# A change to a kernel

A Trainium2 kernel in raw Bass. Each change is traced through the code before it is run; then its result is given, and at the end why.

## The inputs

The reference program's inputs, by name, type and shape:

~~~text
L0_attn_x: float32 [1, 2048, 128]
L0_attn_Wqkv: float32 [128, 384]
L0_attn_bqkv: float32 [384]
L0_attn_Wout: float32 [128, 128]
L0_attn_bout: float32 [128]
L0_ffn_fast_b: float32 [16, 16]
L0_ffn_w_fc: float32 [512, 128]
L0_ffn_w_proj: float32 [128, 512]
L0_ffn_u: float32 [512, 16]
L0_ffn_v: float32 [16, 128]
L0_ffn_gate: float32 []
L1_attn_Wq: float32 [128, 128]
L1_attn_Wk: float32 [128, 128]
L1_attn_Wv: float32 [128, 128]
L1_attn_Wo: float32 [128, 128]
L1_ffn_wq: float32 [128, 128]
L1_ffn_wk: float32 [128, 128]
L1_ffn_wv: float32 [128, 128]
L1_ffn_wo: float32 [128, 128]
L1_ffn_w_router: float32 [128, 8]
L1_ffn_wg: float32 [8, 128, 384]
L1_ffn_wu: float32 [8, 128, 384]
L1_ffn_wd: float32 [8, 384, 128]
L1_ffn_g1: float32 [128]
L1_ffn_g2: float32 [128]
~~~

## The kernel

This version passes the check below. Parts that the changes do not touch are left out, as marked.

~~~python
from contextlib import ExitStack
import numpy as np
import concourse.bass as bass
from concourse import mybir
P = 128
S = 2048
T = S // P
H, D = 16, 8
HQ = 4
NQ = H // HQ
CH = 512
NC = S // CH
TC = CH // P
E = 8
# ... lines 15 to 18 left out
STACK = 8 * D
KROWS = 96
Q_PARTS = (0, 1, 2, 0, 1, 2, 0, 1)
K_PARTS = (0, 0, 0, 1, 1, 1, 2, 2)
SM_SCALE = float(1.0 / np.sqrt(D))
# ... lines 24 to 51 left out
READ = 58
# ... lines 53 to 55 left out
    _, cq, _, i, kc = UNITS[u]
# ... lines 57 to 84 left out
def first_bank(u, alone):
# ... lines 86 to 88 left out
class Chain:
    def __init__(self, eng, sem):
        self.eng, self.sem, self.n = eng, sem, 0
    def then(self, ins):
        self.n += 1
        ins.then_inc(self.sem, 1)
        self.eng.wait_ge(self.sem, self.n)
class Core:
    def __init__(self, nc, ctx):
        self.nc, self.ctx = nc, ctx
    def sb(self, name, shape, dt=F32):
        return self.ctx.enter_context(self.nc.sbuf_tensor(name, shape, dt))
    def sem(self, name):
        return self.ctx.enter_context(self.nc.semaphore(name))
    def dram(self, name, shape, dt):
        return self.nc.dram_tensor(name, shape, dt, kind="Internal").ap()
def fresh(eng, value, most):
    if value is None or isinstance(value, int):
        return value
    with eng.register() as reg:
        eng.reg_mov(reg, value)
        return eng.snap(reg, min_val=0, max_val=most)
# ... lines 111 to 116 stand in the diff
        @block.sync
        def _(sp):
            for dst, src in pairs[0::2]:
                sp.dma_start(dst, src).then_inc(landed, 16)
            sp.wait_ge(landed, 16 * len(pairs))
        @block.scalar
        def _(act):
            for dst, src in pairs[1::2]:
                act.dma_start(dst, src).then_inc(landed, 16)
def begin(nc, core, ps, c, x, others, weights, wo, wo_rows, w_fc, w_proj, fbT, v, uT, gate, fcT, projT):
    ident = c["ident"]
    G = F0 // P
    sums = core.sb("f0_sums", [P, G + 1])
    scale = core.sb("f0_scale", [P, G + 1])
# ... lines 131 to 134 left out
    w_landed, landed, wo_zeroed = core.sem("w_landed"), core.sem("landed"), core.sem("wo_zeroed")
    made, chain, tern_made, small = core.sem("const_made"), core.sem("f0_chain"), core.sem("f0_made"), core.sem("f0_small")
    turned, m1_moved, lowrank = core.sem("f0_turned"), core.sem("f0_m1_moved"), core.sem("f0_lowrank")
# ... lines 138 to 142 left out
        def _(sp):
            for dst, src in weights[0::2]:
                sp.dma_start(dst, src).then_inc(w_landed, 16)
            for dst, src in others[0::2]:
                sp.dma_start(dst, src).then_inc(landed, 16)
            sp.wait_ge(wo_zeroed, 1)
            for dst, src in wo_rows:
                sp.dma_start(dst, src).then_inc(landed, 16)
            sp.wait_ge(landed, 16 * (len(others) + len(wo_rows)))
            sp.wait_ge(w_landed, 16 * len(weights))
        @block.scalar
        def _(act):
            for dst, src in weights[1::2]:
                act.dma_start(dst, src).then_inc(w_landed, 16)
            for dst, src in others[1::2]:
                act.dma_start(dst, src).then_inc(landed, 16)
# ... lines 159 to 205 left out
        def _(pe):
            pe.wait_ge(w_landed, 16 * len(weights))
            pe.matmul(ps[0:RANK, 2, 0:P], fbT[:], v[:], start=True, stop=True).then_inc(small, 1)
            pe.wait_ge(made, 2)
            for y in range(2):
                pe.wait_ge(tern_made, y + 1)
                for g in range(G):
                    ins = pe.transpose(ps[:, y, g * P:(g + 1) * P], tern[:, y, g, :], ident[:])
                ins.then_inc(turned, 1)
            pe.wait_ge(m1_moved, 1)
            pe.matmul(ps[:, 3, :], m1[:], uT[:], start=True, stop=True).then_inc(lowrank, 1)
def norm_transpose(nc, core, ps, ident, tag, src, tok, cols, rms_gain=None, eps=1e-5):
    st = core.sb(f"{tag}_st", [P, T, 6])
    mv = core.sb(f"{tag}_mv", [P, T, 2])
    var = core.sb(f"{tag}_var", [P, T])
    root = core.sb(f"{tag}_root", [P, T])
    rstd = core.sb(f"{tag}_rstd", [P, T])
    chain = core.sem(f"{tag}_chain")
    var_ready, root_ready = core.sem(f"{tag}_var"), core.sem(f"{tag}_root")
    tok_ready, transposed, moved = core.sem(f"{tag}_tok"), core.sem(f"{tag}_tr"), core.sem(f"{tag}_moved")
    with nc.Block() as block:
# ... lines 227 to 251 left out
        def _(act):
            act.wait_ge(var_ready, 1)
            act.activation(root[:], var[:], ACT.Sqrt).then_inc(root_ready, 1)
            for n in range(NC):
                act.wait_ge(transposed, n + 1)
                act.copy(cols[:, n * CH:(n + 1) * CH], ps[:, n, :]).then_inc(moved, 1)
        @block.tensor
        def _(pe):
            for t in range(T):
                pe.wait_ge(tok_ready, t + 1)
                ins = pe.transpose(ps[:, t // TC, (t % TC) * P:(t % TC + 1) * P], tok[:, t, :], ident[:])
                if t % TC == TC - 1:
                    ins.then_inc(transposed, 1)
def split_parts(dve, ch, src, parts, rest):
    ch.then(dve.tensor_copy(parts[:, 0, :], src))
    ch.then(dve.tensor_tensor(rest, src, parts[:, 0, :], ALU.subtract))
    ch.then(dve.tensor_copy(parts[:, 1, :], rest))
    ch.then(dve.tensor_tensor(rest, rest, parts[:, 1, :], ALU.subtract))
    return dve.tensor_copy(parts[:, 2, :], rest)
def project_values(pe, ps, cols, wv, ready):
    for n in range(NC):
        for i in range(TC):
# ... lines 274 to 280 stand in the diff
    parts = core.sb("p0_parts", [P, 2, 3, S], BF16)
    biask = core.sb("p0_biask", [P, 1])
    relu = core.sb("ffn0_relu", [P, 2, G, CH])
    mm, moved, chain, v_ready, v_moved, kb, split, stored = (
        core.sem(f"p0_{n}") for n in ("mm", "moved", "chain", "v_ready", "v_moved", "kb", "split", "stored"))
    up, relued, squared, down, added, biased = (
        core.sem(f"ffn0_{n}") for n in ("up", "relued", "squared", "down", "added", "biased"))
    with nc.Block() as block:
        @block.tensor
        def _(pe):
            for x in range(2):
                for n in range(NC):
                    if x:
                        pe.wait_ge(moved, n + 1)
                    pe.matmul(ps[:, n, :], wqkv[:, x * P:(x + 1) * P], cols[:, n * CH:(n + 1) * CH],
                              start=True, stop=True).then_inc(mm, 1)
            project_values(pe, ps, cols, wqkv[:, 2 * P:3 * P], v_ready)
            for n in range(NC + 1):
# ... lines 299 to 306 left out
                if n:
# ... lines 308 to 313 left out
                    for i in range(TC):
                        for g in range(G):
                            ins = pe.matmul(ps[:, 4 + m % 2, i * P:(i + 1) * P], relu[:, m % 2, g, i * P:(i + 1) * P],
# ... lines 317 to 319 left out
        def _(act):
            act.wait_ge(kb, 1)
            for x in range(2):
                for n in range(NC):
                    act.wait_ge(mm, x * NC + n + 1)
                    act.activation(flat[:, x, n * CH:(n + 1) * CH], ps[:, n, :], ACT.Identity,
                                   bias=(biask[:] if x else bias[:, 0:1]),
                                   scale=(SM_SCALE if x else 1.0)).then_inc(moved, 1)
            for n in range(NC):
                if n >= 2:
                    act.wait_ge(down, n - 1)
                for g in range(G):
                    act.wait_ge(up, n * G + g + 1)
                    act.activation(relu[:, n % 2, g, :], ps[:, g, :], ACT.Relu).then_inc(relued, 1)
        @block.vector
        def _(dve):
# ... lines 336 to 339 left out
            dve.wait_ge(moved, NC)
            split_parts(dve, ch, flat[:, 0, :], parts[:, 0], rest[:]).then_inc(split, 1)
            for n in range(NC):
                dve.wait_ge(v_ready, n + 1)
                dve.tensor_tensor(values[:, n * TC:(n + 1) * TC, :],
                                  ps[:, 4 + n, :].rearrange("p (a b) -> p a b", a=TC),
                                  bias_v[:].rearrange("p (o b) -> p o b", o=1).to_broadcast([P, TC, P]), ALU.add
                                  ).then_inc(v_moved, 1)
            dve.wait_ge(biased, 1)
            for n in range(NC + 1):
                if n < NC:
                    dve.wait_ge(relued, (n + 1) * G)
                    dve.tensor_tensor(relu[:, n % 2], relu[:, n % 2], relu[:, n % 2], ALU.mult).then_inc(squared, 1)
                if n == 1:
                    dve.wait_ge(moved, 2 * NC)
                    split_parts(dve, ch, flat[:, 1, :], parts[:, 1], rest[:]).then_inc(split, 1)
                if n:
                    m = n - 1
                    sl = slice(m * TC, (m + 1) * TC)
                    dve.wait_ge(down, n)
                    dve.tensor_tensor(acc[:, sl, :], ps[:, 4 + m % 2, :].rearrange("p (a b) -> p a b", a=TC),
# ... lines 361 to 425 stand in the diff
    RC = HQ * TC
    part_max = core.sb(f"{tag}_pmax", [P, NC, RC, NC])
    neg_max = core.sb(f"{tag}_nmax", [P, NC, RC])
    max_parts = core.sb(f"{tag}_mparts", [P, NC, 2, RC], BF16)
    max_rows = core.sb(f"{tag}_mrows", [2 * RC, NC, P], BF16)
    dens = core.sb(f"{tag}_dens", [P, HQ * S // P])
    rdens = core.sb(f"{tag}_rdens", [P, HQ * S // P])
    rrows = core.sb(f"{tag}_rrows", [P, S])
    nothing = core.sb(f"{tag}_nothing", [P, 8])
    qs2 = qs[:].rearrange("p a h t -> p (a h t)")
    ks2 = ks[:].rearrange("p a h t -> p (a h t)")
    ctx2 = ctxu[:].rearrange("p a t -> p (a t)")
    QB = HQ * S
    max_dram, den_dram, rden_dram = scratch
    prepared, ticks, ticks_pool = core.sem(f"{tag}_prepared"), core.sem(f"{tag}_ticks"), core.sem(f"{tag}_ticks_pool")
    with nc.Block() as block:
        @block.vector
        def _(dve):
            dve.memset(part_max[:], FLOOR)
            dve.memset(ctxu[:, 0, :], 1.0)
# ... lines 446 to 452 stand in the diff
    neg_ready = core.sem(f"{tag}_neg_ready")
    chain = core.sem(f"{tag}_chain")
    rows_ready = core.sem(f"{tag}_rows_ready")
# ... lines 456 to 461 left out
    ctx_moved = core.sem(f"{tag}_ctx_moved")
# ... lines 463 to 465 left out
    last_scaled, projected = core.sem(f"{tag}_last_scaled"), core.sem(f"{tag}_projected")
    B0, O0 = 3, 7
    with nc.Block() as block:
# ... lines 469 to 482 stand in the diff
                             max_rows[:, cq, :]).then_inc(max_stored, 16)
                sp.wait_ge(max_stored, j * 16 * NC + 16 * (NC + cq + 1))
                sp.dma_start(qs[STACK:STACK + 2, bass.ds(buf, 1), :, cq * CH:(cq + 1) * CH],
                             max_dram[bass.ds(j, 1), cq].rearrange("o (a g i) q -> a o g (i q)", a=2, g=HQ)
                             ).then_inc(max_loaded[cq % 2], 16)
            def normalise(j):
                sp.wait_ge(ctx_moved, j * NC + 1)
                sp.dma_start(den_dram[bass.ds(j, 1)].rearrange("o g t -> (o g) t"),
                             ctx2[D:P:32, bass.ds(j * S, S)]).then_inc(den_out, 16)
# ... lines 492 to 499 left out
                for g in range(HQ):
                    sp.dma_start(rrows[32 * g:32 * g + 32, :],
                                 rden_dram[bass.ds(j, 1), g, :].to_broadcast([32, S])).then_inc(rden_in, 16)
            def body(j, ahead):
                maxima(j, j % 2, 1)
                if ahead:
                    sp.wait_ge(pv_done, j * NG + RING)
                    stage(j + 1, (j + 1) % 2)
                normalise(j)
                maxima(j, j % 2, 2)
# ... lines 510 to 516 stand in the diff
            body(NQ - 1, False)
            normalise(NQ)
        @block.tensor
        def _(pe):
            def first_unit(j, buf, u, alone):
# ... lines 522 to 538 left out
                ins = pe.matmul(ps[:, bank, 0:w], qs2[0:KROWS, bass.ds(buf * QB + g * S + cq * CH + i * P, P)],
                                ks2[0:KROWS, bass.ds(buf * QB + g * S + kc * CH, w)], start=True, stop=not diagonal)
                if diagonal:
                    ins = pe.matmul(ps[:, bank, w - P:w], c["identb"][:], c["future"][:], start=False, stop=True)
# ... lines 543 to 593 left out
            def project(q, n):
                for i in range(TC):
                    t = n * TC + i
                    ins = pe.matmul(ps[:, n, i * P:(i + 1) * P], ctxu[:, 1 + q, t * P:(t + 1) * P], wo[:, q, :],
                                    start=(q == 0 and i == 0), stop=(q == NQ - 1), skip_group_check=True)
                return ins
# ... lines 600 to 613 left out
        def _(act):
            def body(j):
                for k, (cq, t) in enumerate(GROUPS):
                    skip = max(0, t - TC * cq) * P
                    act.wait_ge(pv_done, j * NG + k + 1)
                    for g in range(HQ):
                        act.wait_ge(b_scored, j * HQ * NG + HQ * k + g + 1)
                        act.activation(probs[:, k % RING, g, skip:CH], ps[:, B0 + g, skip:CH],
                                       ACT.Exp).then_inc(exped, 1)
            with act.Fori(0, NQ) as j:
                body(j)
# ... lines 625 to 645 left out
        def _(dve):
# ... lines 647 to 693 left out
            dve.memset(nothing[:, 3:4], 0.0).then_inc(exped, HQ)
            dve.memset(nothing[:, 4:5], 0.0).then_inc(pv_done, RING)
            dve.memset(nothing[:, 5:6], 0.0).then_inc(ctx_moved, 1)
# ... lines 697 to 706 left out
            for n in range(NC):
                x = slice(n * CH, (n + 1) * CH)
                dve.tensor_tensor(ctxu[:, NQ, x], ctxu[:, NQ, x], rrows[:, x], ALU.mult).then_inc(last_scaled, 1)
            for n in range(NC):
                sl = slice(n * TC, (n + 1) * TC)
# ... lines 712 to 779 stand in the diff
                                             ("logits", "left", "pick", "first", "second", "ex"))
    best = core.sb("rt_best", [P, T])
    rank = core.sb("rt_rank", [P, T])
    best2 = core.sb("rt_best2", [P, T])
    tot = core.sb("rt_tot", [P, T])
    scored, chain, shifted, exped = core.sem("rt_scored"), core.sem("rt_chain"), core.sem("rt_shifted"), core.sem("rt_exped")
    def wide(x):
        return x[:].rearrange("p (t o) -> p t o", o=1).to_broadcast(shape)
    with nc.Block() as block:
        @block.tensor
        def _(pe):
            for t in range(T):
                ins = pe.matmul(ps[:, 0, t * E:(t + 1) * E], cols[:, t * P:(t + 1) * P], w_router[:], start=True, stop=True)
            ins.then_inc(scored, 1)
# ... lines 794 to 816 left out
        def _(act):
            act.wait_ge(shifted, 1)
            act.activation(ex[:], ex[:], ACT.Exp).then_inc(exped, 1)
def experts(nc, core, ps, ident, cols, wg, wu, wd, combine, rows_dram, acc, out):
    W = 2 * HID + HC * P
    UE = NC * HC
    G = 3
# ... lines 824 to 832 left out
    nothing = core.sb("moe_nothing", [P, 8])
# ... lines 834 to 836 left out
     down, weigh, added, back, summed, stored, c_split, final) = (core.sem(f"moe_{n}") for n in names)
# ... lines 838 to 841 left out
        pe.matmul(bank, high, x_high, start=first, stop=False)
        pe.matmul(bank, high, x_low, start=False, stop=False)
        return pe.matmul(bank, low, x_high, start=False, stop=last)
    with nc.Block() as block:
# ... lines 846 to 934 left out
        def _(pool):
            with pool.Fori(0, E // 2) as pair:
                e = pair * 2
                for u in range(2 * UE):
                    h_part = (slice(None), (u // HC) % 2, u % HC)
                    pool.wait_ge(high_made, e * UE + u + 1)
                    pool.tensor_tensor(h_low[h_part], hidden[:, u % G, :], h_high[h_part].bitcast(F32),
                                       ALU.subtract).then_inc(low_made, 1)
        @block.vector
        def _(dve):
# ... lines 945 to 968 left out
            with dve.Fori(0, E // 2) as pair:
                e = pair * 2
                for half in range(2):
                    for n in range(NC):
# ... lines 973 to 980 left out
                        if n == 1:
                            dve.wait_ge(placed[1 - half], pair * 48 + 48 * (half + 1))
                            split_weights(e + half + 2, 1 - half)
                            dve.wait_ge(spread_in[1 - half], pair * 16 + 16 * (half + 1))
                add(e, 2 * NC - 1)
            for n in range(NC):
                t = slice(n * TC, (n + 1) * TC)
                dve.wait_ge(back, n + 1)
                dve.tensor_tensor(acc[:, t, :], ps[:, n, :].rearrange("p (a b) -> p a b", a=TC), acc[:, t, :],
                                  ALU.add).then_inc(final, 1)
def build(nc, a, out):
    with ExitStack() as outer:
        core = Core(nc, outer)
        ps = outer.enter_context(nc.psum_tensor("psum", [P, 8, CH], F32))
        c = {"ident": core.sb("ident", [P, P]), "identb": core.sb("identb", [P, P], BF16),
             "future": core.sb("future", [P, P], BF16)}
        ident = c["ident"]
        x = core.sb("x", [P, T, P])
        xn = core.sb("xn", [P, T, P])
        cols = core.sb("cols", [P, S])
        values = core.sb("values", [P, T, P])
        hid = core.sb("hid", [P, T, P])
# ... lines 1003 to 1008 stand in the diff
        rows_dram = core.dram("combine_rows", (E, S), F32)
        def tokens(ap):
            return ap.rearrange("(t p) d -> p t d", p=P)
# ... lines 1012 to 1024 stand in the diff
            bout = w0.sb("bout", [P, P])
            with ExitStack() as early:
                e0 = Core(nc, early)
                wqkv, bias, bias_v = e0.sb("wqkv", [P, 3 * P]), e0.sb("bias", [P, 2]), e0.sb("bias_v", [P, P])
                w_fc, w_proj = e0.sb("w_fc", [P, F0 // P, P]), e0.sb("w_proj", [P, F0])
                fbT, v, uT, gate = e0.sb("fbT", [RANK, RANK]), e0.sb("v", [RANK, P]), e0.sb("uT", [RANK, F0]), e0.sb("gate", [P, 1])
                fcT, projT = e0.sb("fcT", [P, F0]), e0.sb("projT", [P, F0 // P, P])
                weights = [(w_fc[:], a["w_fc"].rearrange("(g p) d -> p g d", p=P)), (w_proj[:], a["w_proj"]),
                           (fbT[:], a["fast_bT"]), (v[:], a["v"]), (uT[:], a["uT"]),
                           (gate[:], a["gate"].partition_broadcast(P))]
                others = [(x[:], tokens(a["x"])), (wqkv[:], a["Wqkv"]), (bias[:], a["bqk"]),
                          (bias_v[:], a["bv"].partition_broadcast(P)), (bout[:], a["bout"].partition_broadcast(P))]
# ... lines 1037 to 1075 stand in the diff
            w_router, g2 = w2.sb("w_router", [P, E]), w2.sb("g2", [P, P])
            order, combine = w2.sb("order", [P, T, E]), w2.sb("combine", [P, T, E])
            s = w2.sem("hid_added")
            load(nc, w2, "l3", [
                (w_router[:], a["w_router"]),
                (g2[:], a["g2"].partition_broadcast(P)), (order[:], a["order"].partition_broadcast(P))])
            norm_transpose(nc, w2, ps, ident, "n3", hid, xn, cols, rms_gain=g2, eps=1e-6)
            with nc.Block() as block:
                @block.vector
                def _(dve):
                    dve.tensor_tensor(x[:], x[:], hid[:], ALU.add).then_inc(s, 1)
            route(nc, w2, ps, cols, w_router, order, combine)
            experts(nc, w2, ps, ident, cols, a["wg"], a["wu"], a["wd"], combine, rows_dram, x, out)
def shape_tables():
    t = np.arange(S, dtype=np.float32)
    f = (1.0 / 10000.0 ** (np.arange(0, D, 2, dtype=np.float32) / D)).astype(np.float32)
    ang = np.einsum("i,j->ij", t, f)
    cos, sin = np.cos(ang).T, np.sin(ang).T
    head = np.arange(P) % D
    sign_pairs = np.where(head % 2, 1.0, -1.0)[:, None].astype(np.float32)
# ... lines 1096 to 1101 stand in the diff
    import concourse.bacc as _bacc
    from concourse.bass_utils import run_bass_kernel_spmd as _run
    i = {k: np.asarray(v) for k, v in inputs.items()}
    head = np.arange(P)
    pairs = head ^ 1
    halves = head ^ (D // 2)
# ... lines 1108 to 1129 left out
~~~

## The check

Each version is built for the chip and then run in the instruction-level simulator with its race detector on. The run must end, and the outputs must be finite and agree with the reference within bounds. A version can fail by a data race, a semaphore race, a deadlock, NaN or inf, wrong values, a read of memory that it has not written, or a refusal by the build. The simulator fills memory that was never written with NaN and refuses most reads of bytes that still belong to an earlier tile.

## Change 1, to the kernel above

~~~diff
--- before.py
+++ after.py
@@ -111,6 +111,22 @@
 def wait_apart(eng, sem, value, ticks):
     eng.wait_ge(sem, value)
     eng.sem_inc(ticks, 1)
+def stage_parts(sp, stack, which, x, parts_dram, j, buf, staged):
+    columns = bass.ds(buf * HQ * S, HQ * S)
+    for r, part in enumerate(which):
+        sp.dma_start(stack[r * D:(r + 1) * D, columns].rearrange("d (h t) -> d h t", h=HQ),
+                     parts_dram[x, part, bass.ds(j * HQ * D, HQ * D), :].rearrange("(h d) t -> d h t", h=HQ)
+                     ).then_inc(staged, 16)
+def clear_maxima(sp, stack, buf, staged):
+    columns = bass.ds(buf * HQ * S, HQ * S)
+    sp.dma_start(stack[STACK:STACK + 2, columns], stack[STACK + 2:STACK + 4, columns]).then_inc(staged, 16)
+def store_and_stage_first(sp, c, parts, parts_dram, split, each, stored, staged):
+    for x, (name, which) in enumerate((("qs", Q_PARTS), ("ks", K_PARTS))):
+        sp.wait_ge(split, each * (x + 1))
+        sp.dma_start(parts_dram[x].rearrange("a p t -> p a t"), parts[:, x]).then_inc(stored, 16)
+        sp.wait_ge(stored, 16 * (x + 1))
+        stage_parts(sp, c[name][:].rearrange("p a h t -> p (a h t)"), which, x, parts_dram, 0, 0, staged)
+    clear_maxima(sp, c["qs"][:].rearrange("p a h t -> p (a h t)"), 0, staged)
 def load(nc, core, tag, pairs):
     landed = core.sem(f"{tag}_landed")
     with nc.Block() as block:
@@ -274,7 +290,7 @@
             t = n * TC + i
             ins = pe.matmul(ps[:, 4 + n, i * P:(i + 1) * P], cols[:, t * P:(t + 1) * P], wv, start=True, stop=True)
         ins.then_inc(ready, 1)
-def qkv_and_ffn(nc, core, ps, cols, wqkv, bias, bias_v, values, parts_dram, fcT, projT, bout, acc):
+def qkv_and_ffn(nc, core, ps, c, cols, wqkv, bias, bias_v, values, parts_dram, fcT, projT, bout, acc, staged):
     G = F0 // P
     flat = core.sb("p0_qk", [P, 2, S])
     rest = core.sb("p0_rest", [P, S])
@@ -361,65 +377,8 @@
                                       acc[:, sl, :], ALU.add).then_inc(added, 1)
         @block.sync
         def _(sp):
-            for x in range(2):
-                sp.wait_ge(split, x + 1)
-                sp.dma_start(parts_dram[x].rearrange("a p t -> p a t"), parts[:, x]).then_inc(stored, 16)
-            sp.wait_ge(stored, 32)
-def qkv_rope(nc, core, ps, tag, cols, wq, wqr, wk, wkr, wv, cos, sin, values, finish, k_scale, parts_dram=None,
-             out=None):
-    flat = out if out is not None else core.sb(f"{tag}_qk", [P, 2, S])
-    turn = core.sb(f"{tag}_turn", [P, S])
-    mm, used, chain = core.sem(f"{tag}_mm"), core.sem(f"{tag}_used"), core.sem(f"{tag}_chain")
-    vmm, split, stored = core.sem(f"{tag}_vmm"), core.sem(f"{tag}_split"), core.sem(f"{tag}_stored")
-    vmoved = core.sem(f"{tag}_vmoved")
-    parts = core.sb(f"{tag}_parts", [P, 2, 3, S], BF16) if parts_dram is not None else None
-    with nc.Block() as block:
-        @block.tensor
-        def _(pe):
-            for x, (w, wr) in enumerate(((wq, wqr), (wk, wkr))):
-                for n in range(NC):
-                    u = x * NC + n
-                    if u >= 2:
-                        pe.wait_ge(used, 2 * (u - 1))
-                    for y, ww in enumerate((w, wr)):
-                        ins = pe.matmul(ps[:, 2 * (u % 2) + y, :], ww, cols[:, n * CH:(n + 1) * CH],
-                                        start=True, stop=True)
-                    ins.then_inc(mm, 1)
-            project_values(pe, ps, cols, wv, vmm)
-        @block.vector
-        def _(dve):
-            ch = Chain(dve, chain)
-            for x in range(2):
-                s = k_scale if x else 1.0
-                for n in range(NC):
-                    u = x * NC + n
-                    sl = slice(n * CH, (n + 1) * CH)
-                    dve.wait_ge(mm, u + 1)
-                    dve.scalar_tensor_tensor(out=flat[:, x, sl], in0=ps[:, 2 * (u % 2), :], scalar=s,
-                                             in1=cos[:, sl], op0=ALU.mult, op1=ALU.mult).then_inc(used, 1)
-                    dve.scalar_tensor_tensor(out=turn[:, sl], in0=ps[:, 2 * (u % 2) + 1, :], scalar=s,
-                                             in1=sin[:, sl], op0=ALU.mult, op1=ALU.mult).then_inc(used, 1)
-                dve.wait_ge(used, 2 * NC * (x + 1))
-                ch.then(dve.tensor_tensor(flat[:, x, :], flat[:, x, :], turn[:], ALU.add))
-                if finish == "relu":
-                    ch.then(dve.tensor_scalar(flat[:, x, :], flat[:, x, :], 0.0, None, ALU.max))
-                else:
-                    split_parts(dve, ch, flat[:, x, :], parts[:, x], turn[:]).then_inc(split, 1)
-                    dve.wait_ge(split, x + 1)
-        @block.scalar
-        def _(act):
-            for n in range(NC):
-                act.wait_ge(vmm, n + 1)
-                act.copy(values[:, n * TC:(n + 1) * TC, :],
-                         ps[:, 4 + n, :].rearrange("p (a b) -> p a b", a=TC)).then_inc(vmoved, 1)
-        if parts_dram is not None:
-            @block.sync
-            def _(sp):
-                for x in range(2):
-                    sp.wait_ge(split, x + 1)
-                    sp.dma_start(parts_dram[x].rearrange("a p t -> p a t"), parts[:, x]).then_inc(stored, 16)
-                sp.wait_ge(stored, 32)
-def attention(nc, core, ps, tag, parts_dram, values, c, ctxu, scratch, wo, base, out):
+            store_and_stage_first(sp, c, parts, parts_dram, split, 1, stored, staged)
+def attention(nc, core, ps, tag, parts_dram, values, c, ctxu, scratch, wo, base, out, staged):
     qs, ks = c["qs"], c["ks"]
     probs = core.sb(f"{tag}_probs", [P, RING, HQ, CH])
     vq = core.sb(f"{tag}_vq", [P, T, HQ, 32])
@@ -446,7 +405,6 @@
             dve.memset(vq[:], 0.0).then_inc(prepared, 1)
             dve.wait_ge(prepared, 1)
             dve.memset(vq[:, :, :, D:D + 1], 1.0)
-    staged = core.sem(f"{tag}_staged")
     v_placed = core.sem(f"{tag}_v_placed")
     a_scored = core.sem(f"{tag}_a_scored")
     a_free = core.sem(f"{tag}_a_free")
@@ -469,14 +427,9 @@
         @block.sync
         def _(sp):
             def stage(j, buf):
-                for x, (stack, which) in enumerate(((qs2, Q_PARTS), (ks2, K_PARTS))):
-                    for r, part in enumerate(which):
-                        sp.dma_start(
-                            stack[r * D:(r + 1) * D, bass.ds(buf * QB, QB)].rearrange("d (h t) -> d h t", h=HQ),
-                            parts_dram[x, part, bass.ds(j * HQ * D, HQ * D), :].rearrange("(h d) t -> d h t", h=HQ)
-                        ).then_inc(staged, 16)
-                sp.dma_start(qs2[STACK:STACK + 2, bass.ds(buf * QB, QB)],
-                             qs2[STACK + 2:STACK + 4, bass.ds(buf * QB, QB)]).then_inc(staged, 16)
+                stage_parts(sp, qs2, Q_PARTS, 0, parts_dram, j, buf, staged)
+                stage_parts(sp, ks2, K_PARTS, 1, parts_dram, j, buf, staged)
+                clear_maxima(sp, qs2, buf, staged)
             def maxima(j, buf, cq):
                 sp.wait_ge(rows_ready, j * NC + cq + 1)
                 sp.dma_start(max_dram[bass.ds(j, 1), cq].rearrange("o r q -> (o r) q"),
@@ -510,7 +463,6 @@
                 maxima(j, j % 2, 3)
                 if ahead:
                     maxima(j + 1, (j + 1) % 2, 0)
-            stage(0, 0)
             maxima(0, 0, 0)
             with sp.Fori(0, NQ - 1) as j:
                 body(j, True)
@@ -712,68 +664,262 @@
                 dve.wait_ge(projected, n + 1)
                 dve.tensor_tensor(out[:, sl, :], ps[:, n, :].rearrange("p (a b) -> p a b", a=TC), base[:, sl, :],
                                   ALU.add).then_inc(chain, 1)
-def linear_attention(nc, core, ps, ident, qk, values, wo, blocks, acc):
-    ktok = core.sb("la_ktok", [P, T, P])
-    ones = core.sb("la_ones", [P, 1])
-    vk = core.sb("la_vk", [P, P])
-    kden = core.sb("la_kden", [P, P])
-    ksum = core.sb("la_ksum", [P, 1])
-    den = core.sb("la_den", [P, S])
-    rden = core.sb("la_rden", [P, S])
-    att = core.sb("la_att", [P, S])
-    names = ("turned", "moved", "summed", "chain", "weights", "applied", "normed", "projected", "ones", "added")
-    turned, moved, summed, chain, weights, applied, normed, projected, ones_made, added = (core.sem(f"la_{n}") for n in names)
+def layer1_front(nc, core, ps, c, sooner, later, second_tables, wo_heads, wo_rows, wl, wf, tables, by_token, g1, blocks, heads,
+                 x, xn, hid, cols, values, parts_dram, staged):
+    ident = c["ident"]
+    st, mv = core.sb("n1_st", [P, T, 6]), core.sb("n1_mv", [P, 2, T, 2])
+    var, root, rstd = core.sb("n1_var", [P, 2, T]), core.sb("n1_root", [P, 2, T]), core.sb("n1_rstd", [P, 2, T])
+    q_lin = core.sb("q_lin", [P, S])
+    k_lin = core.sb("k_lin", [P, T, P])
+    v_lin = core.sb("v_lin", [P, T, P + 1])
+    TURNS, RESTS = 3, 4
+    flat, turn = core.sb("flat", [P, TURNS, CH]), core.sb("turn", [P, TURNS, CH])
+    rest = core.sb("rest", [P, RESTS, CH])
+    parts = core.sb("parts1", [P, 2, 3, S], BF16)
+    ksum, kv = core.sb("ksum", [P, 1]), core.sb("kv", [P, P + H])
+    den = core.sb("den", [P, TC, H])
+    names = ("sooner", "later", "tables", "wo_zeroed", "ones", "chain", "var", "root", "tok", "transposed", "moved",
+             "projected", "rotated", "added", "relued", "kv_projected", "v_lin_moved", "v_projected", "v_moved",
+             "part0", "part1", "part2", "rested", "rested2", "stored",
+             "summed", "kv_made", "applied", "normed", "turned", "ctx_moved", "out_projected", "out_added")
+    (sooner_in, later_in, tables_in, wo_zeroed, ones_made, chain, var_ready, root_ready, tok_ready, transposed, moved,
+     projected, rotated, added, relued, kv_projected, v_lin_moved, v_projected, v_moved,
+     part0, part1, part2, rested, rested2, stored,
+     summed, kv_made, applied, normed, turned, ctx_moved, out_projected, out_added) = (core.sem(f"f1_{n}") for n in names)
+    SOONER, LATER, TABLES = 16 * len(sooner), 16 * (len(later) + len(wo_rows)), 16 * len(second_tables)
+    NU2 = 2 * NC
+    halves = ps[:].rearrange("p b (a w) -> p (b a) w", a=2)
+    def chunk(n):
+        return slice(n * CH, (n + 1) * CH)
+    def tiles(n):
+        return slice(n * TC, (n + 1) * TC)
+    def pair(u):
+        return 4 + 2 * (u % 2)
+    def quad(n):
+        return 4 * (n % 2)
     with nc.Block() as block:
+        @block.sync
+        def _(sp):
+            for dst, src in sooner:
+                sp.dma_start(dst, src).then_inc(sooner_in, 16)
+            for dst, src in later:
+                sp.dma_start(dst, src).then_inc(later_in, 16)
+            sp.wait_ge(wo_zeroed, 1)
+            for dst, src in wo_rows:
+                sp.dma_start(dst, src).then_inc(later_in, 16)
+            sp.wait_ge(rotated, 2 * NC)
+            for dst, src in second_tables:
+                sp.dma_start(dst, src).then_inc(tables_in, 16)
+            store_and_stage_first(sp, c, parts, parts_dram, part2, NC, stored, staged)
+            sp.wait_ge(later_in, LATER)
+            sp.wait_ge(tables_in, TABLES)
         @block.tensor
         def _(pe):
-            for t in range(T):
-                ins = pe.transpose(ps[:, t // TC, (t % TC) * P:(t % TC + 1) * P], qk[:, 1, t * P:(t + 1) * P], ident[:])
-                if t % TC == TC - 1:
-                    ins.then_inc(turned, 1)
-            pe.wait_ge(ones_made, 1)
-            pe.wait_ge(moved, NC)
-            for t in range(T):
-                pe.matmul(ps[:, 4, 0:P], ktok[:, t, :], values[:, t, :], start=(t == 0), stop=(t == T - 1))
-            for t in range(T):
-                ins = pe.matmul(ps[:, 5, 0:1], ktok[:, t, :], ones[:], start=(t == 0), stop=(t == T - 1))
-            ins.then_inc(summed, 1)
-            pe.wait_ge(weights, 1)
-            for n in range(NC):
-                if n >= 1:
-                    pe.wait_ge(normed, n)
-                pe.matmul(ps[:, 6, :], kden[:], qk[:, 0, n * CH:(n + 1) * CH], start=True, stop=True)
-                pe.matmul(ps[:, 7, :], vk[:], qk[:, 0, n * CH:(n + 1) * CH], start=True, stop=True).then_inc(applied, 1)
-            for n in range(NC):
-                pe.wait_ge(normed, n + 1)
+            def transposes(y, tok, first_bank):
+                for t in range(T):
+                    pe.wait_ge(tok_ready, y * T + t + 1)
+                    ins = pe.transpose(ps[:, first_bank + t // TC, (t % TC) * P:(t % TC + 1) * P], tok[:, t, :], ident[:])
+                    if t % TC == TC - 1:
+                        ins.then_inc(transposed, 1)
+            def project(u, w, wt, x):
+                for y, ww in enumerate((w, wt)):
+                    ins = pe.matmul(ps[:, pair(u) + y, :], ww, cols[:, x], start=True, stop=True)
+                ins.then_inc(projected, 1)
+            transposes(0, xn, 0)
+            pe.wait_ge(sooner_in, SOONER)
+            for n in range(NC):
+                pe.wait_ge(moved, n + 1)
+                if n >= 2:
+                    pe.wait_ge(rotated, 2 * (n - 1))
+                project(n, wl[:, 0, :], wl[:, 1, :], chunk(n))
+            for n in range(NC):
+                if n == 1:
+                    pe.wait_ge(rotated, 2 * NC)
+                if n >= 2:
+                    pe.wait_ge(rotated, 2 * (NC + n - 1))
+                    pe.wait_ge(v_lin_moved, n - 1)
                 for i in range(TC):
                     t = n * TC + i
-                    ins = pe.matmul(ps[:, n, i * P:(i + 1) * P], att[:, t * P:(t + 1) * P], wo[:], start=True, stop=True)
-                ins.then_inc(projected, 1)
+                    ins = pe.matmul(ps[:, quad(n) + i, 0:3 * P], cols[:, t * P:(t + 1) * P],
+                                    wl[:, 2:5, :].rearrange("p a b -> p (a b)"), start=True, stop=True)
+                ins.then_inc(kv_projected, 1)
+            pe.wait_ge(rotated, 2 * (2 * NC - 1))
+            pe.wait_ge(v_lin_moved, NC - 1)
+            transposes(1, hid, 0)
+            pe.wait_ge(later_in, LATER)
+            pe.wait_ge(v_lin_moved, NC)
+            for u in range(NU2):
+                if u < NC:
+                    pe.wait_ge(moved, NC + u + 1)
+                pe.wait_ge(rotated, 2 * (2 * NC + max(0, u - 1)))
+                y = 2 * (u // NC)
+                project(u, wf[:, y, :], wf[:, y + 1, :], chunk(u % NC))
+            for n in range(NC):
+                for t in range(n * TC, (n + 1) * TC):
+                    ins = pe.matmul(ps[:, n, (t % TC) * P:(t % TC + 1) * P], cols[:, t * P:(t + 1) * P], wf[:, 4, :],
+                                    start=True, stop=True)
+                ins.then_inc(v_projected, 1)
+            pe.wait_ge(relued, 2 * NC)
+            pe.wait_ge(ones_made, 1)
+            pe.wait_ge(rotated, 2 * (2 * NC + NU2))
+            for t in range(T):
+                ins = pe.matmul(ps[:, 4, 0:P + 1], k_lin[:, t, :], v_lin[:, t, :], start=(t == 0), stop=(t == T - 1))
+            ins.then_inc(summed, 1)
+            pe.wait_ge(v_moved, NC)
+            pe.wait_ge(kv_made, 1)
+            for t in range(T):
+                ins = pe.matmul(halves[:, t, 0:P + H], q_lin[:, t * P:(t + 1) * P], kv[:], start=True, stop=True)
+                if t % TC == TC - 1:
+                    ins.then_inc(applied, 1)
+            for n in range(NC + 1):
+                if n < NC:
+                    pe.wait_ge(normed, n + 1)
+                    for i in range(TC):
+                        ins = pe.transpose(ps[:, 2 * n, i * P:(i + 1) * P], k_lin[:, n * TC + i, :], ident[:])
+                    ins.then_inc(turned, 1)
+                if n:
+                    pe.wait_ge(ctx_moved, n)
+                    for i in range(TC):
+                        t = (n - 1) * TC + i
+                        ins = pe.matmul(ps[:, 2 * n - 1, i * P:(i + 1) * P], cols[:, t * P:(t + 1) * P], wl[:, 5, :],
+                                        start=True, stop=True)
+                    ins.then_inc(out_projected, 1)
         @block.scalar
         def _(act):
+            def columns(y):
+                for n in range(NC):
+                    act.wait_ge(transposed, y * NC + n + 1)
+                    act.copy(cols[:, chunk(n)], ps[:, n, :]).then_inc(moved, 1)
+            act.wait_ge(var_ready, 1)
+            act.activation(root[:, 0], var[:, 0], ACT.Sqrt).then_inc(root_ready, 1)
+            columns(0)
+            for n in range(NC):
+                act.wait_ge(added, n + 1)
+                act.activation(q_lin[:, chunk(n)], q_lin[:, chunk(n)], ACT.Relu).then_inc(relued, 1)
+            act.wait_ge(var_ready, 2)
+            act.activation(root[:, 1], var[:, 1], ACT.Sqrt).then_inc(root_ready, 1)
+            for n in range(NC):
+                act.wait_ge(kv_projected, n + 1)
+                act.copy(v_lin[:, tiles(n), 0:P], ps[:, quad(n):quad(n) + TC, 2 * P:3 * P]).then_inc(v_lin_moved, 1)
+                act.wait_ge(added, NC + n + 1)
+                act.activation(k_lin[:, tiles(n), :], k_lin[:, tiles(n), :], ACT.Relu).then_inc(relued, 1)
+            columns(1)
+            for u in range(NU2 + 2):
+                if u < NU2:
+                    act.wait_ge(added, 2 * NC + u + 1)
+                    act.copy(parts[:, u // NC, 0, chunk(u % NC)], flat[:, u % TURNS, :]).then_inc(part0, 1)
+                if 1 <= u <= NU2:
+                    act.wait_ge(rested, u)
+                    act.copy(parts[:, (u - 1) // NC, 1, chunk((u - 1) % NC)], rest[:, (u - 1) % RESTS, :]).then_inc(part1, 1)
+                if u >= 2:
+                    act.wait_ge(rested2, u - 1)
+                    act.copy(parts[:, (u - 2) // NC, 2, chunk((u - 2) % NC)], rest[:, (u - 2) % RESTS, :]).then_inc(part2, 1)
+            for n in range(NC):
+                act.wait_ge(v_projected, n + 1)
+                act.copy(values[:, tiles(n), :], ps[:, n, :].rearrange("p (a b) -> p a b", a=TC)).then_inc(v_moved, 1)
             for n in range(NC):
                 act.wait_ge(turned, n + 1)
-                act.copy(ktok[:, n * TC:(n + 1) * TC, :],
-                         ps[:, n, :].rearrange("p (a b) -> p a b", a=TC)).then_inc(moved, 1)
+                act.copy(cols[:, chunk(n)], ps[:, 2 * n, :]).then_inc(ctx_moved, 1)
+        @block.gpsimd
+        def _(pool):
+            pool.memset(wo_heads[:], 0.0).then_inc(wo_zeroed, 1)
+            pool.memset(v_lin[:, :, P:P + 1], 1.0).then_inc(ones_made, 1)
+            def add_turned(m, out):
+                pool.wait_ge(rotated, 2 * (m + 1))
+                pool.tensor_tensor(out, out, turn[:, m % TURNS, :], ALU.add).then_inc(added, 1)
+            for n in range(NC):
+                add_turned(n, q_lin[:, chunk(n)])
+            for n in range(NC):
+                add_turned(NC + n, k_lin[:, tiles(n), :].rearrange("p a b -> p (a b)"))
+            for u in range(NU2 + 2):
+                if u < NU2:
+                    add_turned(2 * NC + u, flat[:, u % TURNS, :])
+                if u >= 2:
+                    v = u - 2
+                    pool.wait_ge(part1, v + 1)
+                    pool.tensor_tensor(rest[:, v % RESTS, :], rest[:, v % RESTS, :], parts[:, v // NC, 1, chunk(v % NC)],
+                                       ALU.subtract).then_inc(rested2, 1)
         @block.vector
         def _(dve):
             ch = Chain(dve, chain)
-            dve.memset(ones[:], 1.0).then_inc(ones_made, 1)
+            def statistics(y, src):
+                for t in range(T):
+                    last = dve.bn_stats(st[:, t, :], src[:, t, :])
+                ch.then(last)
+                for t in range(T):
+                    last = dve.bn_aggr(mv[:, y, t, :], st[:, t, :])
+                ch.then(last)
+            def rotate(m, out, plain, turned_form, cos, sin, scale):
+                if m >= TURNS:
+                    dve.wait_ge(added, m - TURNS + 1)
+                t = turn[:, m % TURNS, :]
+                if len(out.shape) == 4:
+                    t = t.rearrange("p (a h d) -> p a h d", a=TC, h=H)
+                for dst, src, table in ((out, plain, cos), (t, turned_form, sin)):
+                    if scale is None:
+                        dve.tensor_tensor(dst, src, table, ALU.mult).then_inc(rotated, 1)
+                    else:
+                        dve.scalar_tensor_tensor(out=dst, in0=src, scalar=scale, in1=table, op0=ALU.mult, op1=ALU.mult
+                                                 ).then_inc(rotated, 1)
+            statistics(0, x)
+            dve.tensor_scalar(var[:, 0], mv[:, 0, :, 1], 1e-5, None, ALU.add).then_inc(var_ready, 1)
+            dve.wait_ge(root_ready, 1)
+            ch.then(dve.reciprocal(rstd[:, 0], root[:, 0]))
+            for t in range(T):
+                dve.tensor_scalar(xn[:, t, :], x[:, t, :], mv[:, 0, t, 0:1], rstd[:, 0, t:t + 1],
+                                  ALU.subtract, ALU.mult).then_inc(tok_ready, 1)
+            dve.wait_ge(sooner_in, SOONER)
+            for n in range(NC):
+                dve.wait_ge(projected, n + 1)
+                rotate(n, q_lin[:, chunk(n)], ps[:, pair(n), :], ps[:, pair(n) + 1, :],
+                       tables[:, 0, chunk(n)], tables[:, 1, chunk(n)], None)
+            dve.wait_ge(tok_ready, T)
+            statistics(1, xn)
+            ch.then(dve.tensor_tensor(var[:, 1], mv[:, 1, :, 0], mv[:, 1, :, 0], ALU.mult))
+            dve.scalar_tensor_tensor(out=var[:, 1], in0=mv[:, 1, :, 1], scalar=1e-6, in1=var[:, 1],
+                                     op0=ALU.add, op1=ALU.add).then_inc(var_ready, 1)
+            dve.wait_ge(root_ready, 2)
+            ch.then(dve.reciprocal(rstd[:, 1], root[:, 1]))
+            for t in range(T):
+                dve.scalar_tensor_tensor(out=hid[:, t, :], in0=xn[:, t, :], scalar=rstd[:, 1, t:t + 1],
+                                         in1=g1[:], op0=ALU.mult, op1=ALU.mult).then_inc(tok_ready, 1)
+            for n in range(NC):
+                dve.wait_ge(kv_projected, n + 1)
+                four = slice(quad(n), quad(n) + TC)
+                plain, turned_form = (ps[:, four, y * P:(y + 1) * P].rearrange("p a (h d) -> p a h d", h=H) for y in range(2))
+                cos, sin = (by_token[:, y, tiles(n)].rearrange("p a (o d) -> p a o d", o=1).to_broadcast([P, TC, H, D])
+                            for y in range(2))
+                rotate(NC + n, k_lin[:, tiles(n), :].rearrange("p a (h d) -> p a h d", h=H), plain, turned_form, cos, sin, None)
+            dve.wait_ge(tables_in, TABLES)
+            for u in range(NU2 + 1):
+                if u < NU2:
+                    dve.wait_ge(projected, NC + u + 1)
+                    rotate(2 * NC + u, flat[:, u % TURNS, :], ps[:, pair(u), :], ps[:, pair(u) + 1, :],
+                           tables[:, 0, chunk(u % NC)], tables[:, 1, chunk(u % NC)], SM_SCALE if u >= NC else None)
+                if u:
+                    v = u - 1
+                    dve.wait_ge(part0, v + 1)
+                    if v >= RESTS:
+                        dve.wait_ge(part2, v - RESTS + 1)
+                    dve.tensor_tensor(rest[:, v % RESTS, :], flat[:, v % TURNS, :], parts[:, v // NC, 0, chunk(v % NC)],
+                                      ALU.subtract).then_inc(rested, 1)
             dve.wait_ge(summed, 1)
-            ch.then(dve.tensor_copy(ksum[:], ps[:, 5, 0:1]))
-            ch.then(dve.tensor_tensor(vk[:], ps[:, 4, 0:P], blocks[:], ALU.mult))
-            dve.tensor_scalar(kden[:], blocks[:], ksum[:, 0:1], None, ALU.mult).then_inc(weights, 1)
-            for n in range(NC):
-                sl = slice(n * CH, (n + 1) * CH)
+            dve.wait_ge(later_in, LATER)
+            ch.then(dve.tensor_copy(ksum[:], ps[:, 4, P:P + 1]))
+            ch.then(dve.tensor_tensor(kv[:, 0:P], ps[:, 4, 0:P], blocks[:], ALU.mult))
+            dve.tensor_scalar(kv[:, P:], heads[:], ksum[:, 0:1], None, ALU.mult).then_inc(kv_made, 1)
+            for n in range(NC):
                 dve.wait_ge(applied, n + 1)
-                ch.then(dve.tensor_scalar(den[:, sl], ps[:, 6, :], 1e-6, None, ALU.add))
-                ch.then(dve.reciprocal(rden[:, sl], den[:, sl]))
-                dve.tensor_tensor(att[:, sl], ps[:, 7, :], rden[:, sl], ALU.mult).then_inc(normed, 1)
-            for n in range(NC):
-                sl = slice(n * TC, (n + 1) * TC)
-                dve.wait_ge(projected, n + 1)
-                dve.tensor_tensor(acc[:, sl, :], ps[:, n, :].rearrange("p (a b) -> p a b", a=TC), acc[:, sl, :],
-                                  ALU.add).then_inc(added, 1)
+                ch.then(dve.tensor_scalar(den[:], halves[:, tiles(n), P:P + H], 1e-6, None, ALU.add))
+                ch.then(dve.reciprocal(den[:], den[:]))
+                dve.tensor_tensor(k_lin[:, tiles(n), :].rearrange("p a (h d) -> p a h d", h=H),
+                                  halves[:, tiles(n), 0:P].rearrange("p a (h d) -> p a h d", h=H),
+                                  den[:].rearrange("p a (h o) -> p a h o", o=1).to_broadcast([P, TC, H, D]),
+                                  ALU.mult).then_inc(normed, 1)
+            for n in range(NC):
+                dve.wait_ge(out_projected, n + 1)
+                dve.tensor_tensor(x[:, tiles(n), :], ps[:, 2 * n + 1, :].rearrange("p (a b) -> p a b", a=TC),
+                                  x[:, tiles(n), :], ALU.add).then_inc(out_added, 1)
 def route(nc, core, ps, cols, w_router, order, combine):
     shape = [P, T, E]
     logits, left, pick, first, second, ex = (core.sb(f"rt_{n}", shape) for n in
@@ -1003,6 +1149,7 @@
         attending = outer.enter_context(ExitStack())
         stacks = Core(nc, attending)
         c["qs"], c["ks"] = stacks.sb("qs", [P, 2, HQ, S], BF16), stacks.sb("ks", [P, 2, HQ, S], BF16)
+        staged0, staged1 = core.sem("staged0"), core.sem("staged1")
         parts_dram = core.dram("parts", (2, 3, P, S), BF16)
         scratch = [[core.dram(f"maxima{n}", (NQ, NC, 2 * HQ * TC, P), BF16), core.dram(f"sums{n}", (NQ + 1, HQ, S), F32),
                     core.dram(f"rsums{n}", (NQ + 1, HQ, S), F32)] for n in range(2)]
@@ -1012,13 +1159,6 @@
         def quad_rows(wo, dst):
             return [(dst[32 * g:32 * g + D, :, :], wo.rearrange("(q g d) n -> g d q n", q=NQ, g=HQ)[g])
                     for g in range(HQ)]
-        def zero(tag, tensors):
-            z = core.sem(f"{tag}_zero")
-            with nc.Block() as block:
-                @block.vector
-                def _(dve):
-                    for t in tensors:
-                        dve.memset(t[:], 0.0).then_inc(z, 1)
         with ExitStack() as ctx0:
             w0 = Core(nc, ctx0)
             wo = w0.sb("wo0", [P, NQ, P])
@@ -1037,39 +1177,34 @@
                 begin(nc, e0, ps, c, x, others, weights, wo, quad_rows(a["Wout"], wo),
                       w_fc, w_proj, fbT, v, uT, gate, fcT, projT)
                 norm_transpose(nc, e0, ps, ident, "n0", x, xn, cols)
-                qkv_and_ffn(nc, e0, ps, cols, wqkv, bias, bias_v, values, parts_dram, fcT, projT, bout, x)
+                qkv_and_ffn(nc, e0, ps, c, cols, wqkv, bias, bias_v, values, parts_dram, fcT, projT, bout, x, staged0)
             ctxu = w0.sb("ctx0", [P, NQ + 1, S])
             with ExitStack() as att:
-                attention(nc, Core(nc, att), ps, "a0", parts_dram, values, c, ctxu, scratch[0], wo, x, x)
+                attention(nc, Core(nc, att), ps, "a0", parts_dram, values, c, ctxu, scratch[0], wo, x, x, staged0)
         with ExitStack() as ctx1:
             w1 = Core(nc, ctx1)
             wo = w1.sb("wo1", [P, NQ, P])
-            zero("z1", [wo])
             with ExitStack() as early:
                 e1 = Core(nc, early)
-                wl = e1.sb("wl", [P, 6, P])
-                wf = e1.sb("wf", [P, 5, P])
-                g1 = e1.sb("g1", [P, P])
-                cos, sin = e1.sb("cos", [P, S]), e1.sb("sin", [P, S])
-                blocks = e1.sb("blocks", [P, P])
-                load(nc, w1, "l1", [
+                wl, wf = e1.sb("wl", [P, 6, P]), e1.sb("wf", [P, 5, P])
+                g1, blocks, heads = e1.sb("g1", [P, P]), e1.sb("blocks", [P, P]), e1.sb("heads", [P, H])
+                tables = e1.sb("tables", [P, 2, S])
+                by_token = e1.sb("by_token", [P, 2, T, D])
+                sooner = [
                     *[(wl[:, i, :], a[n]) for i, n in enumerate(("Wq", "Wq_turned", "Wk", "Wk_turned", "Wv", "Wo"))],
+                    (tables[:, 0, :], a["cos_pairs"]), (tables[:, 1, :], a["sin_pairs"]),
+                    (by_token[:, 0], a["cos_tokens"].rearrange("(t p) d -> p t d", p=P)),
+                    (by_token[:, 1], a["sin_tokens"].rearrange("(t p) d -> p t d", p=P)),
+                    (g1[:], a["g1"].partition_broadcast(P))]
+                later = [
                     *[(wf[:, i, :], a[n]) for i, n in enumerate(("wq", "wq_turned", "wk", "wk_turned", "wv"))],
-                    (g1[:], a["g1"].partition_broadcast(P)), (blocks[:], a["blocks"]),
-                    (cos[:], a["cos_pairs"]), (sin[:], a["sin_pairs"]), *quad_rows(a["wo"], wo)])
-                norm_transpose(nc, e1, ps, ident, "n1", x, xn, cols)
-                with ExitStack() as lin:
-                    l1 = Core(nc, lin)
-                    qk = l1.sb("la_qk", [P, 2, S])
-                    qkv_rope(nc, l1, ps, "pl", cols, *(wl[:, i, :] for i in range(5)), cos, sin, values, "relu", 1.0, out=qk)
-                    linear_attention(nc, l1, ps, ident, qk, values, wl[:, 5, :], blocks, x)
-                load(nc, w1, "l2", [(cos[:], a["cos_halves"]), (sin[:], a["sin_halves"])])
-                norm_transpose(nc, e1, ps, ident, "n2", xn, hid, cols, rms_gain=g1, eps=1e-6)
-                qkv_rope(nc, e1, ps, "pf", cols, *(wf[:, i, :] for i in range(5)), cos, sin, values, "split", SM_SCALE,
-                         parts_dram=parts_dram)
+                    (blocks[:], a["blocks"]), (heads[:], a["heads"])]
+                second_tables = [(tables[:, 0, :], a["cos_halves"]), (tables[:, 1, :], a["sin_halves"])]
+                layer1_front(nc, e1, ps, c, sooner, later, second_tables, wo, quad_rows(a["wo"], wo), wl, wf, tables, by_token,
+                             g1, blocks, heads, x, xn, hid, cols, values, parts_dram, staged1)
             ctxu = w1.sb("ctx1", [P, NQ + 1, S])
             with ExitStack() as att:
-                attention(nc, Core(nc, att), ps, "a1", parts_dram, values, c, ctxu, scratch[1], wo, xn, hid)
+                attention(nc, Core(nc, att), ps, "a1", parts_dram, values, c, ctxu, scratch[1], wo, xn, hid, staged1)
         attending.close()
         with ExitStack() as ctx2:
             w2 = Core(nc, ctx2)
@@ -1096,6 +1231,9 @@
     sign_halves = np.where(head >= D // 2, 1.0, -1.0)[:, None].astype(np.float32)
     return {"cos_pairs": cos[head // 2], "sin_pairs": sin[head // 2] * sign_pairs,
             "cos_halves": cos[head % (D // 2)], "sin_halves": sin[head % (D // 2)] * sign_halves,
+            "cos_tokens": cos.T[:, np.arange(D) // 2],
+            "sin_tokens": sin.T[:, np.arange(D) // 2] * np.where(np.arange(D) % 2, 1.0, -1.0).astype(np.float32),
+            "heads": (np.arange(P)[:, None] // D == np.arange(H)[None]).astype(np.float32),
             "blocks": (np.arange(P)[:, None] // D == np.arange(P)[None] // D).astype(np.float32),
             "order": np.tile(E - np.arange(E, dtype=np.float32), (T, 1))}
 def kernel(**inputs):
~~~

### Trace

1. The hunks, in order.
- New helpers `stage_parts`, `clear_maxima`, `store_and_stage_first`: DMAs from `parts` to `parts_dram` to buffer 0 of `qs` and `ks`; semaphores `split`, `stored`, `staged`.
- `qkv_and_ffn` gains `c` and `staged`.
- Its sync block calls `store_and_stage_first`; `qkv_rope` goes; `attention` gains `staged`.
- The local `staged` of `attention` goes.
- `stage` calls the helpers.
- `stage(0, 0)` goes.
- `linear_attention` becomes `layer1_front`: one block, all 8 banks, 33 semaphores, rings `flat` and `turn` (3 slots) and `rest` (4).
- `staged0`, `staged1` are made in the outer scope.
- `zero` goes.
- `build` allocates `tables`, `by_token`, `heads` and calls `layer1_front`.
- Host tables `cos_tokens`, `sin_tokens`, `heads`.

2. Early staging. Each store is followed by `sp.wait_ge(stored, 16 * (x + 1))` with one store in flight, so `parts_dram[x]` has landed before `stage_parts` reads it. The count is 8 + 8 + 1 = 17 DMAs, 272, equal to the removed `stage(0, 0)`. In layer 1 `part2 >= 4` and `>= 8` follow the last copy of chunk 3 of q and of k, which depends on parts 0 and 1 through `rested` and `rested2`. The waits on `staged` and the writer of `qs` rows 66 and 67 are left out.

3. Removed blocks. `zero` is replaced by `pool.memset(wo_heads[:], 0.0)`, which `sp.wait_ge(wo_zeroed, 1)` meets. The landed waits of `l1` and `l2` become waits on the full totals `SOONER`, `LATER`, `TABLES`. `tables` is overwritten after `rotated >= 8`, the end of the four q rotations, and reread after `dve.wait_ge(tables_in, TABLES)`.

4. Space in bytes per partition: constants 1024; five token buffers 40960; `qs`, `ks` 65536; `wo1` 2048; weights and tables 24128; statistics 1024; `q_lin`, `k_lin`, `v_lin` 24640; rings 20480; `parts1` 24576; `ksum`, `kv`, `den` 836. Total 205252 against about 208 KiB, a margin of about 7,500 bytes.

5. Operands. GpSimd touches SBUF only. Each VectorE instruction has at most one PSUM tensor input. Matmul outputs are 512, 384, 128, 129 and 144 fp32 columns, each inside a bank; `halves[:, t, 0:144]` fits the 256-column half of bank t // 2. The 4-D operands have three free dims.

6. First norm and q. Transposes fill banks 0 to 3, and `project(n, ...)` waits `moved >= n + 1`. Trips 0 and 1 use banks 4,5 and 6,7; trips 2 and 3 wait `rotated` 2 and 4, the ends of rotations 0 and 1. Rotation 3 rewrites `turn` slot 0 after `added >= 1`.

7. The k and v projection, writer side. Trip 0 writes banks 0 to 3 after `moved >= 4`. Trip 1 writes banks 4 to 7 after `rotated >= 8`. Trip 2 waits `rotated >= 10` and `v_lin_moved >= 1`; trip 3 waits 12 and 2. Both readers of the reused banks have finished.

8. The same projection, reader side. Do two engines read one bank at once? ScalarE runs `act.wait_ge(kv_projected, n + 1)` and then copies `ps[:, quad(n):quad(n) + TC, 2 * P:3 * P]`. VectorE runs `dve.wait_ge(kv_projected, n + 1)` and then `rotate(NC + n, ...)` reads `ps[:, four, y * P:(y + 1) * P]`, with `four` the same four banks, on all 128 partitions.
- Trip 0, banks 0 to 3. The last VectorE wait on ScalarE is `root_ready >= 2`, raised before the copy. `rotate(4)` waits `added >= 2`, a q chunk. The copy has waited on `added >= 4` and `var_ready >= 2`, both raised before `rotate(4)`.
- Trip 1, banks 4 to 7. The copy follows `added >= 5`, which covers `rotate(4)` only; `rotate(5)` waits `added >= 3`.
- Trip 3. The copy follows `added >= 7`, covering `rotate(6)`; `rotate(7)` waits `added >= 5`.
VectorE never waits on `v_lin_moved`. The Trainium skill, page "PSUM — Partial Sum Buffer", states that a ScalarE read and a VectorE read of one bank and quadrant collide even on disjoint columns, and that guarding goes by bank. All four trips hold an unordered pair of that kind.

9. Second norm and full projection. `transposes(1, hid, 0)` waits `rotated >= 14` and `v_lin_moved >= 3`, the readers of trip 2 in banks 0 to 3. `columns(1)` rewrites `cols` after `transposed >= 5`; the k and v matmuls were issued earlier, and the same PSUM page of the Trainium skill states that matmuls complete in program order. `project(u)` waits `rotated` 16, 16, 18, up to 28 at u = 7, plus `v_lin_moved >= 4`. The value matmuls into banks 0 to 3 follow `moved >= 8`.

10. The split pipeline. Is there a cycle? At trip u, GpSimd needs rotation 8 + u and `part1 >= u - 1` (ScalarE trip u - 1). ScalarE needs `added` and `rested2` from GpSimd trip u and `rested` from VectorE trip u. VectorE needs `part0 >= u` (ScalarE trip u - 1). No wait points forward; final counts are 8 each, `added` 16 and `rotated` 32. `rest` is reused at v = 4 after `part2 >= 1`.

11. Reuse of `flat`. Rotation 11 (u = 3) rewrites slot 0. The ScalarE reader is covered by `part0 >= 1`. The VectorE subtraction for v = 0 read slot 0 in trip 1; the waits before the rewrite (`part0 >= 2`, `projected >= 8`, `added >= 9`) trace back only to rotation 9, issued before that subtraction. The read and the rewrite sit on one queue with no semaphore between them.

12. Linear attention. Bank 4 is written after `rotated >= 32`, with `relued >= 8` and `ones_made`. The writes to `halves` follow `v_moved >= 4` and `kv_made`. VectorE reads banks 2n and 2n + 1 after `applied >= n + 1` while TensorE writes higher banks. Bank 2n is rewritten after `normed >= n + 1`, bank 2n - 1 after `ctx_moved >= n`. ScalarE reads even banks and the final adds read odd ones. `den` is now shared: trip 1 writes it directly behind the multiply of trip 0 that reads it, and VectorE does not wait on `normed`. For such a write after a read on one engine, the Trainium skill does not say whether queue order suffices, so this and step 11 stay open.

13. Values. `kv[d, e]` is the masked sum of k times v, `heads * ksum` gives one denominator per head, and `mean² + var + 1e-6` is the mean square. `sin_tokens` carries the sign pattern of `sign_pairs`. The three parts are successive residuals. These agree with the removed code.

14. Weighing. Space, operands, counts and arithmetic close. The first fault met is step 8: ScalarE and VectorE read banks 0 to 3 with no order on any schedule, at trip 0 of the k and v projection. The unguarded rewrites of `flat` and `den` come later and are less certain. The forecast is a race reported as a PSUM bank conflict; a pass needs the detector to accept two readers in one bank and both same-engine rewrites.

Verdict before the run: it fails with a data race (chance of passing: 27 in 100).

### Result

The version failed with a data race.

~~~text
PsumBankConflict: PSUM bank conflict (core 0): DVE READ(psum) and the earlier Activation READ(psum) both use PSUM bank 0, partitions 0-31, and nothing orders them: the earlier instruction is Activation instruction #685 and engine DVE is only synchronized with Activation instructions through #684.
Prior Instruction I-9106 : ACT TensorCopy wait:S[f1_kv_projected]>=1 out=[dt.float32@v_lin_set:[[2064, 128], [129, 4], [1, 128]]] in=[dt.float32@psum_set+256:[[4096, 128], [512, 4], [1, 128]]]  update:S[f1_v_lin_moved]++1
Current Instruction I-9374 : DVE TensorTensor wait:S[f1_added]>=2 out=[dt.float32@k_lin_set:[[2048, 128], [1, 512]]] in=[dt.float32@psum_set:[[4096, 128], [512, 4], [1, 128]], dt.float32@by_token_set:[[256, 128], [8, 4], [0, 16], [1, 8]]] op=AluOpType.mult  update:S[f1_rotated]++1
~~~

## Trying a fix

Step 8 already found this fault. The earlier read is the ScalarE copy into `v_lin` (I-9106), which raises `f1_v_lin_moved`. The current one is `rotate(4)` (I-9374), which waits only for `f1_added` >= 2. Both read bank 0 of trip 0, and VectorE never waits for the copy.

~~~diff
--- before.py
+++ after.py
@@ -886,4 +886,5 @@
             for n in range(NC):
                 dve.wait_ge(kv_projected, n + 1)
+                dve.wait_ge(v_lin_moved, n + 1)
                 four = slice(quad(n), quad(n) + TC)
                 plain, turned_form = (ps[:, four, y * P:(y + 1) * P].rearrange("p a (h d) -> p a h d", h=H) for y in range(2))
~~~

Each rotation now follows the ScalarE copy of its own four banks, in all four trips. No cycle arises: copy n needs `kv_projected`, `var_ready` and the Relu of chunk n - 1, which needs only rotation NC + n - 1. A reused bank is rewritten after `rotated`, so later copies are ordered too. No count or space changes. The remaining risk is the same-engine rewrites of `flat` and `den`, which the first stop may have hidden. Chance of passing: 77 in 100.

The patched version failed with a data race.

~~~text
RaceCondition: Single-core race (core 0)
WRITE(flat) without proper synchronization with prior op READ(flat) which is DVE instruction #981, but this WRITE is only synchronized with DVE instructions through #980.
Prior Instruction I-9402 : DVE TensorTensor wait:S[f1_part0]>=1 out=[dt.float32@rest_set:[[2048, 128], [1, 512]]] in=[dt.float32@flat_set:[[1536, 128], [1, 512]], dt.bfloat16@parts1_set:[[12288, 128], [1, 512]]] op=AluOpType.subtract  update:S[f1_rested]++1
Current Instruction I-9411 : DVE TensorTensor wait:S[f1_added]>=9 out=[dt.float32@flat_set:[[1536, 128], [1, 512]]] in=[dt.float32@psum_set+3072:[[4096, 128], [1, 512]], dt.float32@tables_set+1536:[[4096, 128], [1, 512]]] op=AluOpType.mult  update:S[f1_rotated]++1
~~~

### A second try, on top of the first

The first fault is gone; the run now shows another that it hid, the one step 11 left open. I-9402, DVE instruction #981, is the subtraction for v = 0; it reads `flat` slot 0 in trip 1 and raises `f1_rested`. I-9411 is rotation 11, at u = 3, which rewrites that slot. Its wait, `f1_added` >= 9, and VectorE's earlier waits cover DVE instructions only through #980. The added `rotate(2 * NC + u, flat[:, u % TURNS, :], ...)` sets it off: a ring slot comes back three trips later without a wait on VectorE's own reader. The repair can supply `rested` >= u - TURNS + 1 from u = 3 on. The same slip stands at `den`, step 12: trip n rewrites it behind the unwaited multiply of trip n - 1. There `normed` >= n supplies the order.

~~~diff
--- before.py
+++ after.py
@@ -896,4 +896,6 @@
                 if u < NU2:
                     dve.wait_ge(projected, NC + u + 1)
+                    if u >= TURNS:
+                        dve.wait_ge(rested, u - TURNS + 1)
                     rotate(2 * NC + u, flat[:, u % TURNS, :], ps[:, pair(u), :], ps[:, pair(u) + 1, :],
                            tables[:, 0, chunk(u % NC)], tables[:, 1, chunk(u % NC)], SM_SCALE if u >= NC else None)
@@ -912,4 +914,6 @@
             for n in range(NC):
                 dve.wait_ge(applied, n + 1)
+                if n:
+                    dve.wait_ge(normed, n)
                 ch.then(dve.tensor_scalar(den[:], halves[:, tiles(n), P:P + H], 1e-6, None, ALU.add))
                 ch.then(dve.reciprocal(den[:], den[:]))
~~~

At u the wait asks `rested` >= u - 2, while u - 1 subtractions are already issued, so it is met and covers the slot's last VectorE reader; ScalarE and GpSimd are covered by `part0` and `added`. `normed` >= n names the multiply just issued. Neither wait points forward, and no count changes. The other rings, `turn` and `rest`, have cross-engine waits. What remains is a hidden fault in the rest of layer 1 or in later left-out lines. Chance of passing: 84 in 100.

The patched version passed the check.

The pass confirms that the three waits suffice for this check; the patched version was not run on a chip. They cure both reported faults. The price is the overlap of each ScalarE copy with the rotation of its four banks, an overlap that was itself the fault. The `kv_projected` wait beside the new one is now redundant, since the copy has waited on it. No run tested the `den` hunk alone, so its need is not proven.

## Why change 1 failed

The PSUM page of the Trainium skill, named in step 8, decides the first fault: order is owed per bank and quadrant, between two readers too. On a chip, an overlap raises `PSUM_COLLISION` and the readers mostly get wrong data; this kernel on a chip is not run. Before the change, `qkv_rope` kept the readers apart: VectorE read banks 0 to 3 and ScalarE banks 4 to 7.

The second rule comes from the run after the first try: the detector asks for a wait between a read and a later write of the same bytes on VectorE, although both stand in one queue. Whether a chip would meet this second fault is not shown by any run here. The removed code met it: its `flat` held all of q and k, `turn` was rewritten behind `dve.wait_ge(split, x + 1)` in the "split" call and behind the `Chain` waits in the "relu" call, and each trip had its own slice of `den`.

The trace in hindsight. The forecast of a PSUM bank conflict was right, and step 8 decided it: it named the copy, `rotate(4)` and its wait on `added`. Step 2 rested on left-out lines: the waits on `staged` and the writer of `qs` rows 66 and 67. The run after the first try settled the doubt of step 11, since the detector refused the rewrite of `flat`. The like doubt of step 12 on `den` was never tested alone: the patched version guards both rewrites.

To carry over. When one matmul output packs several results into a PSUM bank and ScalarE and VectorE each take their own columns, check that one read is ordered after the other's completion, directly or through other waits, wherever they share a bank and quadrant. A shared wait on the matmul's semaphore orders neither reader against the other. When a whole buffer becomes a ring, check each slot's readers again, the rewriting engine's own included.
